# A change to a kernel

A Trainium2 kernel in Tile. Each change is traced through the code before it is run; then its result is given, and at the end why.

## The inputs

From the reference program:

~~~python
kernel_name = 'mk_prb_d2_jaxref_r4_2d12f4'
~~~

The reference program's inputs, by name, type and shape:

~~~text
L0_attn_x: float32 [1, 2048, 512]
L0_attn_Wqkv: float32 [512, 1536]
L0_attn_bqkv: float32 [1536]
L0_attn_Wo: float32 [512, 512]
L0_attn_bo: float32 [512]
L0_ffn_Wg: float32 [2, 512]
L0_ffn_W0a: float32 [1024, 512]
L0_ffn_b0a: float32 [1024]
L0_ffn_W0b: float32 [512, 1024]
L0_ffn_b0b: float32 [512]
L0_ffn_W1a: float32 [1024, 512]
L0_ffn_b1a: float32 [1024]
L0_ffn_W1b: float32 [512, 1024]
L0_ffn_b1b: float32 [512]
L1_attn_log_decay: float32 [16]
L1_attn_Wq: float32 [512, 512]
L1_attn_Wk: float32 [512, 512]
L1_attn_Wv: float32 [512, 512]
L1_attn_Wo: float32 [512, 512]
L1_attn_Wg1: float32 [512, 32]
L1_attn_Wg2: float32 [32, 512]
L1_attn_norm_w: float32 [512]
L1_ffn_w1: float32 [1408, 512]
L1_ffn_w2: float32 [1408, 512]
L1_ffn_w3: float32 [512, 1408]
~~~

## The kernel

This version passes the check below.

~~~python
from contextlib import ExitStack
import concourse.bass as bass
import concourse.tile as tile
from concourse import mybir
from concourse.bass import ds, ts
from concourse.masks import make_identity
from concourse._compat import with_exitstack
F32 = mybir.dt.float32
F32R = mybir.dt.float32r
AF = mybir.ActivationFunctionType
ALU = mybir.AluOpType
AX = mybir.AxisListType
PSUM = bass.MemoryType.PSUM
P = 128
N = 2048
H = 512
KC = H // P
NT = N // P
SB = 512
NSB = N // SB
LB = 256
TPS = SB // P
NH = 16
HD = H // NH
HPG = P // HD
NG = NH // HPG
F0 = 1024
FC0 = F0 // P
F1 = 1408
FC1 = F1 // P
LN_EPS = 1e-5
RMS_EPS = 1e-5
Q_EPS = 1e-8
MASKED = -1e30
SLOPES = [1.0 / 2 ** (k / 2) for k in range(NH)]
@with_exitstack
def block_kernel(
    ctx: ExitStack,
    tc: tile.TileContext,
    x: bass.AP,
    Wqkv: bass.AP,
    bqkv: bass.AP,
    Wo0: bass.AP,
    bo: bass.AP,
    WgT: bass.AP,
    W0aT: bass.AP,
    b0a: bass.AP,
    W0bT: bass.AP,
    b0b: bass.AP,
    W1aT: bass.AP,
    b1a: bass.AP,
    W1bT: bass.AP,
    b1b: bass.AP,
    ld: bass.AP,
    Wq: bass.AP,
    Wk: bass.AP,
    Wv: bass.AP,
    Wo1: bass.AP,
    Wg1: bass.AP,
    Wg2: bass.AP,
    norm_w: bass.AP,
    w1T: bass.AP,
    w2T: bass.AP,
    w3T: bass.AP,
    out: bass.AP,
):
    nc = tc.nc
    ctx.enter_context(nc.allow_non_contiguous_dma(reason="bias and decay vectors laid along partitions"))
    const = ctx.enter_context(tc.tile_pool(name="const", bufs=1))
    resid = ctx.enter_context(tc.tile_pool(name="resid", bufs=1))
    wide = ctx.enter_context(tc.tile_pool(name="wide", bufs=1))
    lnp = ctx.enter_context(tc.tile_pool(name="lnp", bufs=2))
    psa = ctx.enter_context(tc.tile_pool(name="psa", bufs=4, space=PSUM))
    psb = ctx.enter_context(tc.tile_pool(name="psb", bufs=2, space=PSUM))
    psc = ctx.enter_context(tc.tile_pool(name="psc", bufs=2, space=PSUM))
    def ps_a():
        return psa.tile([P, 512], F32, tag="a", name="ps_a")
    def ps_b():
        return psb.tile([P, 512], F32, tag="b", name="ps_b")
    def ps_c():
        return psc.tile([P, 512], F32, tag="c", name="ps_c")
    xr = [resid.tile([P, H], F32, tag=f"x{t}", name=f"x{t}") for t in range(NT)]
    def load_x(tiles):
        for t in tiles:
            nc.sync.dma_start(out=xr[t], in_=x[ts(t, P), :])
    load_x(range(TPS))
    ident = const.tile([P, P], F32, tag="ident", name="ident")
    make_identity(nc, ident)
    neg_half = const.tile([P, NH], F32, tag="neg_half", name="neg_half")
    nc.gpsimd.memset(neg_half, -0.5)
    def columns(ap, n, tag):
        t = const.tile([P, n], F32, tag=tag, name=tag)
        nc.gpsimd.dma_start(out=t, in_=ap.rearrange("(c p) -> p c", p=P))
        return t
    def rows(pool, ap, tag):
        t = pool.tile([P, ap.shape[0]], F32, tag=tag, name=tag)
        nc.gpsimd.dma_start(out=t, in_=ap.partition_broadcast(P))
        return t
    def layernorm_T(t, xT, tl):
        stats = lnp.tile([P, 6], F32, tag="stats", name="stats")
        nc.vector.bn_stats(stats, xr[t])
        mv = lnp.tile([P, 2], F32, tag="mv", name="mv")
        nc.vector.bn_aggr(mv, stats)
        ve = lnp.tile([P, 1], F32, tag="ve", name="ve")
        nc.vector.tensor_scalar(ve, mv[:, 1:2], LN_EPS, None, ALU.add)
        rstd = lnp.tile([P, 1], F32, tag="rstd", name="rstd")
        nc.gpsimd.tensor_tensor(rstd, ve, neg_half[:, 0:1], ALU.pow)
        xn = lnp.tile([P, H], F32, tag="xn", name="xn")
        nc.vector.tensor_scalar(xn, xr[t], mv[:, 0:1], rstd, ALU.subtract, ALU.mult)
        pt = ps_b()
        for c in range(KC):
            nc.tensor.transpose(pt[:, ts(c, P)], xn[:, ts(c, P)], ident)
        nc.scalar.copy(xT[:, :, ts(tl, P)], pt.rearrange("p (c n) -> p c n", c=KC))
    xnT = []
    with tc.tile_pool(name="fw", bufs=1) as fw, tc.tile_pool(name="fh", bufs=1) as fh, tc.tile_pool(
        name="ft", bufs=3
    ) as ft:
        wg = fw.tile([P, KC, 2], F32, tag="wg", name="wg")
        nc.sync.dma_start(out=wg, in_=WgT.rearrange("(c p) e -> p c e", p=P))
        wa, wb = [], []
        for e, (a, b) in enumerate(((W0aT, W0bT), (W1aT, W1bT))):
            at = fw.tile([P, KC, F0], F32, tag=f"wa{e}", name=f"wa{e}")
            for c in range(KC):
                nc.sync.dma_start(out=at[:, c, :], in_=a[ts(c, P), :])
            bt = fw.tile([P, FC0, H], F32, tag=f"wb{e}", name=f"wb{e}")
            for c in range(0, FC0, 2):
                nc.sync.dma_start(
                    out=bt[:, c : c + 2, :], in_=b[ds(c * P, 2 * P), :].rearrange("(c p) h -> p c h", p=P)
                )
            wa.append(at)
            wb.append(bt)
        load_x(range(TPS, NT))
        ba = [columns(b0a, FC0, "b0a"), columns(b1a, FC0, "b1a")]
        bb = [rows(fw, b0b, "b0b"), rows(fw, b1b, "b1b")]
        bo_r = rows(fw, bo, "bo")
        for sb in range(NSB):
            xT = wide.tile([P, KC, SB], F32, tag=f"w{sb}", name=f"xnT{sb}")
            xnT.append(xT)
            masks = []
            for tl in range(TPS):
                t = sb * TPS + tl
                layernorm_T(t, xT, tl)
                nc.gpsimd.tensor_tensor(xr[t], xr[t], bo_r, ALU.add)
                pg = ps_b()
                for c in range(KC):
                    nc.tensor.matmul(
                        pg[:, 0:2], xT[:, c, ts(tl, P)], wg[:, c, :], start=(c == 0), stop=(c == KC - 1)
                    )
                lg = ft.tile([P, 2], F32, tag="lg", name="lg", bufs=2)
                nc.vector.tensor_copy(lg, pg[:, 0:2])
                mk = ft.tile([P, 2], F32, tag=f"mk{tl}", name="mk", bufs=2)
                nc.vector.tensor_tensor(mk[:, 0:1], lg[:, 0:1], lg[:, 1:2], ALU.is_ge)
                nc.vector.tensor_scalar(mk[:, 1:2], mk[:, 0:1], -1.0, 1.0, ALU.mult, ALU.add)
                masks.append(mk)
            for e in range(2):
                hT = fh.tile([P, FC0, SB], F32, tag=f"h{e}", name=f"hT{e}")
                for f in range(FC0):
                    ph = ps_a()
                    for c in range(KC):
                        nc.tensor.matmul(
                            ph, wa[e][:, c, ts(f, P)], xT[:, c, :], start=(c == 0), stop=(c == KC - 1)
                        )
                    if e == 0:
                        nc.scalar.activation(hT[:, f, :], ph, AF.Gelu, bias=ba[0][:, f : f + 1])
                    else:
                        nc.vector.tensor_scalar(hT[:, f, :], ph, ba[1][:, f : f + 1], 0.0, ALU.add, ALU.max)
                for tl in range(TPS):
                    t = sb * TPS + tl
                    po = ps_c()
                    for f in range(FC0):
                        nc.tensor.matmul(
                            po, hT[:, f, ts(tl, P)], wb[e][:, f, :], start=(f == 0), stop=(f == FC0 - 1)
                        )
                    oe = ft.tile([P, H], F32, tag="oe", name="oe")
                    nc.vector.tensor_tensor(oe, po, bb[e], ALU.add)
                    nc.vector.scalar_tensor_tensor(
                        xr[t], oe, masks[tl][:, e : e + 1], xr[t], ALU.mult, ALU.add
                    )
    with tc.tile_pool(name="ac", bufs=1) as ac, tc.tile_pool(name="aw", bufs=2) as aw, tc.tile_pool(
        name="aq", bufs=1
    ) as aq, tc.tile_pool(name="ab", bufs=1) as ab, tc.tile_pool(name="asr", bufs=6) as asr, tc.tile_pool(
        name="apt", bufs=4
    ) as apt, tc.tile_pool(name="asm", bufs=6) as asm:
        bqk = columns(bqkv[0 : 2 * H], 2 * NG, "bqk")
        bv = rows(ac, bqkv[2 * H : 3 * H], "bv")
        scale = float(1.0 / HD**0.5)
        for g in range(NG):
            w3 = aw.tile([P, KC, 3, P], F32, tag="wqkv", name="wqkv", bufs=1)
            for k in range(3):
                nc.sync.dma_start(
                    out=w3[:, :, k, :],
                    in_=Wqkv[:, ds(k * H + g * P, P)].rearrange("(c p) e -> p c e", p=P),
                )
            wo = aw.tile([P, H], F32, tag="wo", name="wo")
            nc.sync.dma_start(out=wo, in_=Wo0[ts(g, P), :])
            qT = aq.tile([P, N], F32, tag="qT", name="qT")
            kT = aq.tile([P, N], F32, tag="kT", name="kT")
            v = aq.tile([P, NT, P], F32, tag="v", name="v")
            for sb in range(NSB):
                pq = ps_a()
                for c in range(KC):
                    nc.tensor.matmul(pq, w3[:, c, 0, :], xnT[sb][:, c, :], start=(c == 0), stop=(c == KC - 1))
                nc.vector.tensor_scalar(qT[:, ts(sb, SB)], pq, bqk[:, g : g + 1], scale, ALU.add, ALU.mult)
                pk = ps_a()
                for c in range(KC):
                    nc.tensor.matmul(pk, w3[:, c, 1, :], xnT[sb][:, c, :], start=(c == 0), stop=(c == KC - 1))
                nc.scalar.activation(kT[:, ts(sb, SB)], pk, AF.Identity, bias=bqk[:, NG + g : NG + g + 1])
                pv = ps_a()
                for tl in range(TPS):
                    for c in range(KC):
                        nc.tensor.matmul(
                            pv[:, ts(tl, P)],
                            xnT[sb][:, c, ts(tl, P)],
                            w3[:, c, 2, :],
                            start=(c == 0),
                            stop=(c == KC - 1),
                        )
                nc.vector.tensor_tensor(
                    v[:, ts(sb, TPS), :],
                    pv.rearrange("p (t e) -> p t e", t=TPS),
                    bv[:, ts(g, P)].unsqueeze(1).to_broadcast([P, TPS, P]),
                    ALU.add,
                )
            bias = []
            for hh in range(HPG):
                bt = ab.tile([P, N], F32, tag=f"bias{hh}", name=f"bias{hh}")
                nc.gpsimd.iota(
                    bt, pattern=[[1, N]], base=P - N, channel_multiplier=-1, allow_small_or_imprecise_dtypes=True
                )
                nc.gpsimd.affine_select(
                    out=bt[:, N - P :],
                    in_=bt[:, N - P :],
                    pattern=[[-1, P]],
                    compare_op=ALU.is_ge,
                    fill=MASKED,
                    base=0,
                    channel_multiplier=1,
                )
                nc.vector.tensor_scalar(bt, bt, SLOPES[g * HPG + hh], None, ALU.mult)
                bias.append(bt)
            def scores(ib, heads):
                nj = ib + 1
                nch = (nj + 3) // 4
                off = N - nj * P
                srow = [asr.tile([P, N], F32, tag="srow", name="srow") for _ in heads]
                mx = [asm.tile([P, 4], F32, tag="mx", name="mx") for _ in heads]
                for ch in range(nch):
                    w = min(512, nj * P - ch * 512)
                    cols = ds(ch * 512, w)
                    pss = []
                    for hh in heads:
                        hp = ds(hh * HD, HD)
                        ps = ps_a()
                        nc.tensor.matmul(ps[:, 0:w], qT[hp, ts(ib, P)], kT[hp, cols], start=True, stop=True)
                        pss.append(ps)
                    for i, hh in enumerate(heads):
                        nc.vector.tensor_tensor_reduce(
                            out=srow[i][:, cols],
                            in0=pss[i][:, 0:w],
                            in1=bias[hh][:, ds(off + ch * 512, w)],
                            scale=1.0,
                            scalar=-3e38,
                            op0=ALU.add,
                            op1=ALU.max,
                            accum_out=mx[i][:, ch : ch + 1],
                        )
                for i in range(len(heads)):
                    nm = asm.tile([P, 1], F32, tag="nm", name="nm")
                    nc.vector.tensor_reduce(nm, mx[i][:, 0:nch], AX.X, ALU.max, negate=True)
                    den = asm.tile([P, 1], F32, tag="den", name="den")
                    row = srow[i][:, 0 : nj * P]
                    nc.scalar.activation(row, row, AF.Exp, bias=nm, accum_out=den)
                    rden = asm.tile([P, 1], F32, tag="rden", name="rden")
                    nc.vector.reciprocal(rden, den)
                    nc.vector.tensor_scalar(row, row, rden, None, ALU.mult)
                return srow
            def values(ib, heads, srow, po):
                nj = ib + 1
                for q4 in range((nj + 3) // 4):
                    nb = min(4, nj - q4 * 4)
                    pTs = []
                    for i in range(len(heads)):
                        pt = ps_b()
                        for k in range(nb):
                            nc.tensor.transpose(pt[:, ts(k, P)], srow[i][:, ts(q4 * 4 + k, P)], ident)
                        pT = apt.tile([P, 512], F32, tag="pT", name="pT")
                        if i == 0:
                            nc.scalar.copy(pT[:, 0 : nb * P], pt[:, 0 : nb * P])
                        else:
                            nc.vector.tensor_copy(pT[:, 0 : nb * P], pt[:, 0 : nb * P])
                        pTs.append(pT)
                    for k in range(nb):
                        jb = q4 * 4 + k
                        for i, hh in enumerate(heads):
                            hp = ds(hh * HD, HD)
                            nc.tensor.matmul(
                                po[hp, 0:P], v[:, jb, hp], pTs[i][:, ts(k, P)], start=(jb == 0), stop=(jb == ib)
                            )
            def project(ib, po):
                aoT = asm.tile([P, P], F32, tag="aoT", name="aoT", bufs=2)
                nc.scalar.copy(aoT, po[:, 0:P])
                py = ps_c()
                nc.tensor.matmul(py, aoT, wo, start=True, stop=True)
                nc.vector.tensor_tensor(xr[ib], py, xr[ib], ALU.add)
            units = [(ib, pair) for ib in range(NT) for pair in range(HPG // 2)]
            ready = scores(0, (0, 1))
            for n, (ib, pair) in enumerate(units):
                now = ready
                if n + 1 < len(units):
                    nib, npair = units[n + 1]
                    ready = scores(nib, (2 * npair, 2 * npair + 1))
                if pair == 0:
                    po = ps_c()
                values(ib, (2 * pair, 2 * pair + 1), now, po)
                if pair == HPG // 2 - 1:
                    project(ib, po)
    wproj = []
    for i, wsrc in enumerate((Wq, Wk, Wv, Wo1)):
        wt = wide.tile([P, KC, H], F32, tag=f"w{i}", name=f"wproj{i}")
        nc.sync.dma_start(out=wt, in_=wsrc.rearrange("(c p) e -> p c e", p=P))
        wproj.append(wt)
    wq, wk, wv, wo = wproj
    wg1 = const.tile([P, KC, HD], F32, tag="wg1", name="wg1")
    nc.sync.dma_start(out=wg1, in_=Wg1.rearrange("(c p) e -> p c e", p=P))
    wg2 = const.tile([HD, H], F32, tag="wg2", name="wg2")
    nc.sync.dma_start(out=wg2, in_=Wg2)
    nw = columns(norm_w, KC, "nw")
    for c in range(KC):
        nc.vector.tensor_scalar(wo[:, c, :], wo[:, c, :], nw[:, c : c + 1], None, ALU.mult)
    w123p = ctx.enter_context(tc.tile_pool(name="w123", bufs=1))
    xn2p = ctx.enter_context(tc.tile_pool(name="xn2", bufs=1))
    ones = const.tile([P, P], F32, tag="ones", name="ones")
    nc.gpsimd.memset(ones, 1.0)
    def quantize(wsrc, m, per, pool, raw, tag):
        n = wsrc.shape[0] // P
        wq = pool.tile([P, n, m], F32R, tag=tag, name=tag)
        parts = [(c, min(per, n - c)) for c in range(0, n, per)]
        sums = raw.tile([P, len(parts)], F32, tag="sums", name="sums")
        def stream(c, k):
            wr = raw.tile([P, per, m], F32, tag="raw", name="raw", bufs=2)
            nc.sync.dma_start(
                out=wr[:, 0:k, :], in_=wsrc[ds(c * P, k * P), :].rearrange("(c p) h -> p c h", p=P)
            )
            return wr
        for i, (c, k) in enumerate(parts):
            wr = stream(c, k)
            nc.vector.tensor_reduce(
                sums[:, i : i + 1],
                wr[:, 0:k, :].rearrange("p c h -> p (c h)"),
                AX.X,
                ALU.add,
                apply_absolute_value=True,
            )
        col = raw.tile([P, 1], F32, tag="col", name="col")
        nc.vector.tensor_reduce(col, sums, AX.X, ALU.add)
        pz = ps_b()
        nc.tensor.matmul(pz[:, 0:1], ones, col, start=True, stop=True)
        cut = raw.tile([P, 2], F32, tag="cut", name="cut")
        nc.vector.tensor_scalar(cut[:, 0:1], pz[:, 0:1], 1.0 / (H * F1), Q_EPS, ALU.mult, ALU.add)
        nc.vector.tensor_scalar(cut[:, 1:2], cut[:, 0:1], -0.5, None, ALU.mult)
        nc.vector.tensor_scalar(cut[:, 0:1], cut[:, 0:1], 0.5, None, ALU.mult)
        for c, k in parts:
            wr = stream(c, k)
            q = wq[:, c : c + k, :]
            nc.vector.tensor_scalar(q, wr[:, 0:k, :], cut[:, 1:2], None, ALU.is_lt)
            nc.vector.scalar_tensor_tensor(q, wr[:, 0:k, :], cut[:, 0:1], q, ALU.is_gt, ALU.subtract)
        return wq
    with tc.tile_pool(name="lc", bufs=1) as lc, tc.tile_pool(name="lq", bufs=1) as lq, tc.tile_pool(
        name="lt", bufs=2
    ) as lt:
        ldr = rows(lc, ld, "ldr")
        ldc = lc.tile([P, NG], F32, tag="ldc", name="ldc")
        ld_hg = ld.rearrange("(g hh) -> hh g", hh=HPG)
        for hh in range(HPG):
            nc.gpsimd.dma_start(out=ldc[ts(hh, HD), :], in_=ld_hg[hh].partition_broadcast(HD))
        diff = lc.tile([P, P], F32, tag="diff", name="diff")
        nc.gpsimd.iota(
            diff, pattern=[[1, P]], base=0, channel_multiplier=-1, allow_small_or_imprecise_dtypes=True
        )
        nc.vector.tensor_scalar(diff, diff, 0.0, None, ALU.max)
        dT = lc.tile([P, HPG, NG, P], F32, tag="dT", name="dT")
        for h in range(NH):
            dst = dT[:, h % HPG, h // HPG, :]
            nc.scalar.activation(dst, diff, AF.Exp, scale=ldr[:, h : h + 1])
            nc.gpsimd.affine_select(
                out=dst, in_=dst, pattern=[[1, P]], compare_op=ALU.is_ge, fill=0.0, base=0, channel_multiplier=-1
            )
        cp1 = lc.tile([P, P], F32, tag="cp1", name="cp1")
        nc.gpsimd.iota(
            cp1, pattern=[[1, P]], base=1, channel_multiplier=0, allow_small_or_imprecise_dtypes=True
        )
        qdec = lc.tile([P, NG, P], F32, tag="qdec", name="qdec")
        for g in range(NG):
            nc.scalar.activation(qdec[:, g, :], cp1, AF.Exp, scale=ldc[:, g : g + 1])
        rest = lc.tile([P, 1], F32, tag="rest", name="rest")
        nc.gpsimd.iota(
            rest, pattern=[[1, 1]], base=P - 1, channel_multiplier=-1, allow_small_or_imprecise_dtypes=True
        )
        kdec = lc.tile([P, NH], F32, tag="kdec", name="kdec")
        nc.scalar.activation(kdec, ldr, AF.Exp, scale=rest)
        cdec = lc.tile([P, NG], F32, tag="cdec", name="cdec")
        nc.scalar.activation(cdec, ldc, AF.Exp, scale=float(P))
        own = lc.tile([P, P], F32, tag="own", name="own")
        nc.gpsimd.memset(own, 0.0)
        for hh in range(HPG):
            nc.gpsimd.memset(own[ts(hh, HD), ts(hh, HD)], 1.0)
        rms_eps = lc.tile([P, 1], F32, tag="rms_eps", name="rms_eps")
        nc.gpsimd.memset(rms_eps, RMS_EPS)
        S = lc.tile([P, NG, P], F32, tag="S", name="S")
        nc.gpsimd.memset(S, 0.0)
        xn2T = []
        for lb in range(N // LB):
            sb, base = lb * LB // SB, lb * LB % SB
            if base == 0:
                xn2T.append(xn2p.tile([P, KC, SB], F32, tag=f"xn2{sb}", name=f"xn2T{sb}"))
            xT = xn2T[sb][:, :, ds(base, LB)]
            for tl in range(LB // P):
                layernorm_T(lb * LB // P + tl, xT, tl)
            if lb == 2:
                w1 = quantize(w1T, F1, 1, w123p, lc, "w1")
            qT = lq.tile([P, NG, LB], F32, tag="qT", name="qT")
            kT = lq.tile([P, NG, LB], F32, tag="kT", name="kT")
            for dst, w in ((qT, wq), (kT, wk)):
                for g in range(NG):
                    pp = ps_a()
                    for c in range(KC):
                        nc.tensor.matmul(
                            pp[:, 0:LB], w[:, c, ts(g, P)], xT[:, c, :], start=(c == 0), stop=(c == KC - 1)
                        )
                    nc.scalar.activation(dst[:, g, :], pp[:, 0:LB], AF.Silu)
            v = lq.tile([P, LB // P, H], F32, tag="v", name="v")
            for tl in range(LB // P):
                pp = ps_a()
                for c in range(KC):
                    nc.tensor.matmul(pp, xT[:, c, ts(tl, P)], wv[:, c, :], start=(c == 0), stop=(c == KC - 1))
                nc.scalar.activation(v[:, tl, :], pp, AF.Silu)
            pg1 = ps_a()
            for c in range(KC):
                nc.tensor.matmul(pg1[0:HD, 0:LB], wg1[:, c, :], xT[:, c, :], start=(c == 0), stop=(c == KC - 1))
            g1T = lq.tile([HD, LB], F32, tag="g1T", name="g1T")
            nc.vector.tensor_copy(g1T, pg1[0:HD, 0:LB])
            sg = lq.tile([P, NG, LB], F32, tag="sg", name="sg")
            for g in range(NG):
                pp = ps_a()
                nc.tensor.matmul(pp[:, 0:LB], wg2[:, ts(g, P)], g1T, start=True, stop=True)
                nc.scalar.activation(sg[:, g, :], pp[:, 0:LB], AF.Sigmoid)
            for tl in range(LB // P):
                t = lb * LB // P + tl
                tok = ts(tl, P)
                qd = lt.tile([P, NG, P], F32, tag="qd", name="qd")
                nc.gpsimd.tensor_tensor(qd, qT[:, :, tok], qdec, ALU.mult)
                pk = ps_b()
                for g in range(NG):
                    nc.tensor.transpose(pk[:, ts(g, P)], kT[:, g, tok], ident)
                kd = lt.tile([P, H], F32, tag="kd", name="kd")
                nc.vector.tensor_tensor(
                    kd.rearrange("p (h d) -> p h d", h=NH),
                    pk.rearrange("p (h d) -> p h d", h=NH),
                    kdec.unsqueeze(2).to_broadcast([P, NH, HD]),
                    ALU.mult,
                )
                pss = [ps_a() for _ in range(HPG)]
                for g in range(NG):
                    for hh in range(HPG):
                        hp = ds(hh * HD, HD)
                        nc.tensor.matmul(
                            pss[hh][:, ts(g, P)], kT[hp, g, tok], qT[hp, g, tok], start=True, stop=True
                        )
                sT = []
                for hh in range(HPG):
                    st = lt.tile([P, NG, P], F32, tag=f"sT{hh}", name=f"sT{hh}", bufs=1)
                    nc.vector.tensor_tensor(
                        st, pss[hh].rearrange("p (g c) -> p g c", g=NG), dT[:, hh, :, :], ALU.mult
                    )
                    sT.append(st)
                po = ps_c()
                for g in range(NG):
                    nc.tensor.matmul(po[:, ts(g, P)], S[:, g, :], qd[:, g, :], start=True, stop=False)
                    for hh in range(HPG):
                        nc.tensor.matmul(
                            po[ts(hh, HD), ts(g, P)],
                            v[:, tl, ds(g * P + hh * HD, HD)],
                            sT[hh][:, g, :],
                            start=False,
                            stop=True,
                        )
                if t < NT - 1:
                    pkv = ps_b()
                    for g in range(NG):
                        nc.tensor.matmul(
                            pkv[:, ts(g, P)], kd[:, ts(g, P)], v[:, tl, ts(g, P)], start=True, stop=True
                        )
                    kv = lt.tile([P, NG, P], F32, tag="kv", name="kv")
                    nc.vector.tensor_tensor(
                        kv,
                        pkv.rearrange("p (g e) -> p g e", g=NG),
                        own.unsqueeze(1).to_broadcast([P, NG, P]),
                        ALU.mult,
                    )
                    for g in range(NG):
                        nc.vector.scalar_tensor_tensor(
                            S[:, g, :], S[:, g, :], cdec[:, g : g + 1], kv[:, g, :], ALU.mult, ALU.add
                        )
                og = lt.tile([P, NG, P], F32, tag="og", name="og")
                nc.vector.tensor_tensor(og, po.rearrange("p (g c) -> p g c", g=NG), sg[:, :, tok], ALU.mult)
                sq = lt.tile([P, H], F32, tag="sq", name="sq", bufs=1)
                ogf = og.rearrange("p g c -> p (g c)")
                nc.gpsimd.tensor_tensor(sq, ogf, ogf, ALU.mult)
                pm = ps_b()
                nc.tensor.matmul(pm, own, sq, start=True, stop=True)
                rms = lt.tile([P, H], F32, tag="rms", name="rms", bufs=1)
                nc.scalar.activation(rms, pm, AF.Sqrt, bias=rms_eps, scale=1.0 / HD)
                nc.vector.reciprocal(rms, rms)
                onT = lt.tile([P, NG, P], F32, tag="onT", name="onT")
                nc.vector.tensor_tensor(onT.rearrange("p g c -> p (g c)"), ogf, rms, ALU.mult)
                py = ps_c()
                for c in range(KC):
                    nc.tensor.matmul(py, onT[:, c, :], wo[:, c, :], start=(c == 0), stop=(c == KC - 1))
                nc.vector.tensor_tensor(xr[t], py, xr[t], ALU.add)
    with tc.tile_pool(name="bc", bufs=1) as bc, tc.tile_pool(name="bh", bufs=1) as bh, tc.tile_pool(
        name="bt", bufs=2
    ) as btp:
        w2 = quantize(w2T, F1, 1, bc, btp, "w2")
        w3 = quantize(w3T, H, 3, bc, btp, "w3")
        for sb in range(NSB):
            xs = [
                wide.tile([P, KC, SB], F32R, tag=f"w{2 * (sb % 2) + i}", name=f"xs{i}{sb}") for i in range(2)
            ]
            nc.gpsimd.tensor_copy(xs[0], xn2T[sb])
            nc.vector.tensor_tensor(xs[1], xn2T[sb], xs[0], ALU.subtract)
            py = [ps_c(), ps_c(), ps_b(), ps_b()]
            def outputs(f, hid):
                for tl in range(TPS):
                    for i in range(2):
                        nc.tensor.matmul(
                            py[tl],
                            hid[i][:, ts(tl, P)],
                            w3[:, f, :],
                            start=(f == 0 and i == 0),
                            stop=(f == FC1 - 1 and i == 1),
                        )
            before = None
            for f in range(FC1):
                p1 = ps_a()
                p2 = ps_a()
                for pp, w in ((p1, w1), (p2, w2)):
                    for c in range(KC):
                        for i in range(2):
                            nc.tensor.matmul(
                                pp,
                                w[:, c, ts(f, P)],
                                xs[i][:, c, :],
                                start=(c == 0 and i == 0),
                                stop=(c == KC - 1 and i == 1),
                            )
                s1 = btp.tile([P, SB], F32, tag="s1", name="s1")
                nc.scalar.activation(s1, p1, AF.Sigmoid)
                hf = btp.tile([P, SB], F32, tag="hf", name="hf")
                nc.vector.tensor_tensor(hf, p2, s1, ALU.mult)
                hid = [bh.tile([P, SB], F32R, tag=f"hid{i}", name=f"hid{i}", bufs=3) for i in range(2)]
                nc.scalar.copy(hid[0], hf)
                nc.vector.tensor_tensor(hid[1], hf, hid[0], ALU.subtract)
                if before is not None:
                    outputs(f - 1, before)
                before = hid
            outputs(FC1 - 1, before)
            for tl in range(TPS):
                t = sb * TPS + tl
                yo = btp.tile([P, H], F32, tag="yo", name="yo")
                nc.vector.tensor_tensor(yo, py[tl], xr[t], ALU.add)
                nc.sync.dma_start(out=out[ts(t, P), :], in_=yo)
_INS = [
    ("L0_attn_x", False),
    ("L0_attn_Wqkv", False),
    ("L0_attn_bqkv", False),
    ("L0_attn_Wo", False),
    ("L0_attn_bo", False),
    ("L0_ffn_Wg", True),
    ("L0_ffn_W0a", True),
    ("L0_ffn_b0a", False),
    ("L0_ffn_W0b", True),
    ("L0_ffn_b0b", False),
    ("L0_ffn_W1a", True),
    ("L0_ffn_b1a", False),
    ("L0_ffn_W1b", True),
    ("L0_ffn_b1b", False),
    ("L1_attn_log_decay", False),
    ("L1_attn_Wq", False),
    ("L1_attn_Wk", False),
    ("L1_attn_Wv", False),
    ("L1_attn_Wo", False),
    ("L1_attn_Wg1", False),
    ("L1_attn_Wg2", False),
    ("L1_attn_norm_w", False),
    ("L1_ffn_w1", True),
    ("L1_ffn_w2", True),
    ("L1_ffn_w3", True),
]
def kernel(**inputs):
    import numpy as _np
    import concourse.bacc as _bacc
    import concourse.tile as _tile
    from concourse import mybir as _mybir
    from concourse.bass_utils import run_bass_kernel_spmd as _run
    nc = _bacc.Bacc("TRN2", target_bir_lowering=False, num_devices=1)
    arrays, args = {}, []
    for name, transposed in _INS:
        a = _np.asarray(inputs[name])
        if name == "L0_attn_x":
            a = a.reshape(N, H)
        a = _np.ascontiguousarray(a.T if transposed else a)
        arrays[f"in_{name}_dram"] = a
        args.append(nc.dram_tensor(f"in_{name}_dram", a.shape, _mybir.dt.from_np(a.dtype), kind="ExternalInput").ap())
    args.append(nc.dram_tensor("out_0_dram", (N, H), F32, kind="ExternalOutput").ap())
    with _tile.TileContext(nc) as tc:
        block_kernel(tc, *args)
    r = _run(nc, [arrays], core_ids=[0])
    return r.results[0]["out_0_dram"].reshape(1, N, H)
~~~

## The check

Each version is built for the chip and then run in the instruction-level simulator with its race detector on. The run must end, and the outputs must be finite and agree with the reference within bounds. A version can fail by a data race, a semaphore race, a deadlock, NaN or inf, wrong values, a read of memory that it has not written, or a refusal by the build. The simulator fills memory that was never written with NaN and refuses most reads of bytes that still belong to an earlier tile. Tile gives a tile its slot at its first write; tiles of one tag take their slots in the order in which the code first writes them, while other ready work may be reordered; a deadlock over slots is found when the kernel is built. The race detector takes semaphore waits and drains, with what follows from them, as order. Queue order serves between TensorE's matmuls and transposes, except in the row-tile case below; on another engine it does not order a compute instruction's write after an earlier compute instruction's read, whatever the distance. It also counts as data races, when nothing orders them, two engines on one PSUM bank and 32-partition quadrant, reads included; two matmuls from different row tiles of one tiling mode into one bank and quadrant; and two Pool instructions in which different Q7 cores both read or both write the same 16 partitions, the cores being counted from each operand's start partition. A wait on an engine's compute instruction covers its earlier compute instructions. Most reads of SBUF or PSUM bytes last written under another tensor's name are refused, padding included.

## Change 1, to the kernel above

~~~diff
--- before.py
+++ after.py
@@ -176,35 +176,120 @@
                     nc.vector.scalar_tensor_tensor(
                         xr[t], oe, masks[tl][:, e : e + 1], xr[t], ALU.mult, ALU.add
                     )
-    with tc.tile_pool(name="ac", bufs=1) as ac, tc.tile_pool(name="aw", bufs=2) as aw, tc.tile_pool(
-        name="aq", bufs=1
-    ) as aq, tc.tile_pool(name="ab", bufs=1) as ab, tc.tile_pool(name="asr", bufs=6) as asr, tc.tile_pool(
-        name="apt", bufs=4
-    ) as apt, tc.tile_pool(name="asm", bufs=6) as asm:
+    with tc.tile_pool(name="ac", bufs=1) as ac, tc.tile_pool(name="aw", bufs=1) as aw, tc.tile_pool(
+        name="ast", bufs=1
+    ) as ast, tc.tile_pool(name="apt", bufs=8) as apt, tc.tile_pool(name="asm", bufs=2) as asm:
         bqk = columns(bqkv[0 : 2 * H], 2 * NG, "bqk")
         bv = rows(ac, bqkv[2 * H : 3 * H], "bv")
         scale = float(1.0 / HD**0.5)
-        for g in range(NG):
-            w3 = aw.tile([P, KC, 3, P], F32, tag="wqkv", name="wqkv", bufs=1)
+        TW = SB + P
+        dist = ac.tile([P, TW], F32, tag="dist", name="dist")
+        nc.gpsimd.iota(
+            dist, pattern=[[1, TW]], base=0, channel_multiplier=-1, allow_small_or_imprecise_dtypes=True
+        )
+        nc.gpsimd.affine_select(
+            out=dist[:, SB:],
+            in_=dist[:, SB:],
+            pattern=[[-1, P]],
+            compare_op=ALU.is_ge,
+            fill=MASKED,
+            base=0,
+            channel_multiplier=1,
+        )
+        miss = ac.tile([P, TPS, 4], F32, tag="miss", name="miss")
+        nc.gpsimd.iota(
+            miss[:, :, 0:3],
+            pattern=[[0, TPS], [SB, 3]],
+            base=-3 * SB - SB // 2,
+            channel_multiplier=1,
+            allow_small_or_imprecise_dtypes=True,
+        )
+        nc.gpsimd.iota(
+            miss[:, :, 3:4],
+            pattern=[[P, TPS], [0, 1]],
+            base=-SB - SB // 2,
+            channel_multiplier=1,
+            allow_small_or_imprecise_dtypes=True,
+        )
+        kpos = ac.tile([P, NT], F32, tag="kpos", name="kpos")
+        nc.gpsimd.iota(
+            kpos,
+            pattern=[[P, NT]],
+            base=-12 * P - SB // 2,
+            channel_multiplier=1,
+            allow_small_or_imprecise_dtypes=True,
+        )
+        kbias = ac.tile([P, NH, NT], F32, tag="kbias", name="kbias")
+        for h in range(NH):
+            nc.vector.tensor_scalar(kbias[:, h, :], kpos, SLOPES[h], None, ALU.mult)
+        pick32 = ac.tile([P, HPG, P], F32, tag="pick32", name="pick32")
+        nc.gpsimd.memset(pick32, 0.0)
+        for base in (0, -HPG):
+            nc.gpsimd.affine_select(
+                out=pick32,
+                in_=pick32,
+                pattern=[[-1, HPG], [0, P]],
+                compare_op=ALU.not_equal,
+                fill=1.0,
+                base=base,
+                channel_multiplier=1,
+            )
+        pick = ac.tile([P, HPG, P], F32R, tag="pick", name="pick")
+        nc.vector.tensor_copy(pick, pick32)
+        mq = ac.tile([P, TPS, P], F32, tag="mq", name="mq")
+        nc.gpsimd.memset(mq, 0.0)
+        group = {}
+        unit = {}
+        def open_group(g):
+            w3 = aw.tile([P, KC, 3, P], F32, tag="wqkv", name="wqkv")
             for k in range(3):
                 nc.sync.dma_start(
                     out=w3[:, :, k, :],
                     in_=Wqkv[:, ds(k * H + g * P, P)].rearrange("(c p) e -> p c e", p=P),
                 )
             wo = aw.tile([P, H], F32, tag="wo", name="wo")
-            nc.sync.dma_start(out=wo, in_=Wo0[ts(g, P), :])
-            qT = aq.tile([P, N], F32, tag="qT", name="qT")
-            kT = aq.tile([P, N], F32, tag="kT", name="kT")
-            v = aq.tile([P, NT, P], F32, tag="v", name="v")
-            for sb in range(NSB):
-                pq = ps_a()
-                for c in range(KC):
-                    nc.tensor.matmul(pq, w3[:, c, 0, :], xnT[sb][:, c, :], start=(c == 0), stop=(c == KC - 1))
-                nc.vector.tensor_scalar(qT[:, ts(sb, SB)], pq, bqk[:, g : g + 1], scale, ALU.add, ALU.mult)
-                pk = ps_a()
-                for c in range(KC):
-                    nc.tensor.matmul(pk, w3[:, c, 1, :], xnT[sb][:, c, :], start=(c == 0), stop=(c == KC - 1))
-                nc.scalar.activation(kT[:, ts(sb, SB)], pk, AF.Identity, bias=bqk[:, NG + g : NG + g + 1])
+            for k, hh in enumerate((0, 2, 1, 3)):
+                nc.sync.dma_start(out=wo[ts(k, HD), :], in_=Wo0[ds(g * P + hh * HD, HD), :])
+            bias, gone = [], ac.tile([P, HPG, TPS, 4], F32, tag="gone", name="gone", bufs=2)
+            for hh in range(HPG):
+                slope = SLOPES[g * HPG + hh] / scale
+                bt = ac.tile([P, TW], F32, tag=f"bias{hh}", name=f"bias{hh}")
+                nc.vector.tensor_scalar(bt, dist, slope, None, ALU.mult)
+                nc.vector.tensor_scalar(gone[:, hh], miss, slope, None, ALU.mult)
+                bias.append(bt)
+            group[g] = {"w3": w3, "wo": wo, "bias": bias, "gone": gone, "K": {}, "v": {}}
+        def project(g, sb):
+            gr = group[g]
+            w3 = gr["w3"]
+            def stack(k, pp):
+                b = bqk[:, k * NG + g : k * NG + g + 1]
+                hi = ast.tile([P, SB], F32R, tag=f"hi{k}", name=f"hi{k}")
+                nc.scalar.activation(hi, pp, AF.Identity, bias=b)
+                lo = ast.tile([P, SB], F32R, tag=f"lo{k}", name=f"lo{k}")
+                nc.vector.scalar_tensor_tensor(lo, pp, b, hi, ALU.add, ALU.subtract)
+                st = ast.tile(
+                    [P, HPG, SB], F32R, tag=f"st{k}", name=("Qs", "Ks")[k], bufs=(2, 5)[k]
+                )
+                for r, half in enumerate(((hi, hi, lo, lo), (hi, lo, hi, lo))[k]):
+                    for hh in range(HPG):
+                        nc.sync.dma_start(
+                            out=st[ts(r, HD), hh, :].bitcast(F32), in_=half[ts(hh, HD), :].bitcast(F32)
+                        )
+                return st
+            def qk(k):
+                def step():
+                    pp = ps_a()
+                    for c in range(KC):
+                        nc.tensor.matmul(
+                            pp, w3[:, c, k, :], xnT[sb][:, c, :], start=(c == 0), stop=(c == KC - 1)
+                        )
+                    st = stack(k, pp)
+                    if k == 0:
+                        unit[g, sb] = {"Q": st}
+                    else:
+                        gr["K"][sb] = st
+                return step
+            def values():
                 pv = ps_a()
                 for tl in range(TPS):
                     for c in range(KC):
@@ -215,105 +300,176 @@
                             start=(c == 0),
                             stop=(c == KC - 1),
                         )
-                nc.vector.tensor_tensor(
-                    v[:, ts(sb, TPS), :],
-                    pv.rearrange("p (t e) -> p t e", t=TPS),
-                    bv[:, ts(g, P)].unsqueeze(1).to_broadcast([P, TPS, P]),
-                    ALU.add,
-                )
-            bias = []
-            for hh in range(HPG):
-                bt = ab.tile([P, N], F32, tag=f"bias{hh}", name=f"bias{hh}")
-                nc.gpsimd.iota(
-                    bt, pattern=[[1, N]], base=P - N, channel_multiplier=-1, allow_small_or_imprecise_dtypes=True
-                )
-                nc.gpsimd.affine_select(
-                    out=bt[:, N - P :],
-                    in_=bt[:, N - P :],
-                    pattern=[[-1, P]],
-                    compare_op=ALU.is_ge,
-                    fill=MASKED,
-                    base=0,
-                    channel_multiplier=1,
-                )
-                nc.vector.tensor_scalar(bt, bt, SLOPES[g * HPG + hh], None, ALU.mult)
-                bias.append(bt)
-            def scores(ib, heads):
-                nj = ib + 1
-                nch = (nj + 3) // 4
-                off = N - nj * P
-                srow = [asr.tile([P, N], F32, tag="srow", name="srow") for _ in heads]
-                mx = [asm.tile([P, 4], F32, tag="mx", name="mx") for _ in heads]
-                for ch in range(nch):
-                    w = min(512, nj * P - ch * 512)
-                    cols = ds(ch * 512, w)
-                    pss = []
-                    for hh in heads:
-                        hp = ds(hh * HD, HD)
-                        ps = ps_a()
-                        nc.tensor.matmul(ps[:, 0:w], qT[hp, ts(ib, P)], kT[hp, cols], start=True, stop=True)
-                        pss.append(ps)
-                    for i, hh in enumerate(heads):
-                        nc.vector.tensor_tensor_reduce(
-                            out=srow[i][:, cols],
-                            in0=pss[i][:, 0:w],
-                            in1=bias[hh][:, ds(off + ch * 512, w)],
-                            scale=1.0,
-                            scalar=-3e38,
-                            op0=ALU.add,
-                            op1=ALU.max,
-                            accum_out=mx[i][:, ch : ch + 1],
-                        )
-                for i in range(len(heads)):
-                    nm = asm.tile([P, 1], F32, tag="nm", name="nm")
-                    nc.vector.tensor_reduce(nm, mx[i][:, 0:nch], AX.X, ALU.max, negate=True)
-                    den = asm.tile([P, 1], F32, tag="den", name="den")
-                    row = srow[i][:, 0 : nj * P]
-                    nc.scalar.activation(row, row, AF.Exp, bias=nm, accum_out=den)
-                    rden = asm.tile([P, 1], F32, tag="rden", name="rden")
-                    nc.vector.reciprocal(rden, den)
-                    nc.vector.tensor_scalar(row, row, rden, None, ALU.mult)
-                return srow
-            def values(ib, heads, srow, po):
-                nj = ib + 1
-                for q4 in range((nj + 3) // 4):
-                    nb = min(4, nj - q4 * 4)
-                    pTs = []
-                    for i in range(len(heads)):
-                        pt = ps_b()
-                        for k in range(nb):
-                            nc.tensor.transpose(pt[:, ts(k, P)], srow[i][:, ts(q4 * 4 + k, P)], ident)
-                        pT = apt.tile([P, 512], F32, tag="pT", name="pT")
-                        if i == 0:
-                            nc.scalar.copy(pT[:, 0 : nb * P], pt[:, 0 : nb * P])
-                        else:
-                            nc.vector.tensor_copy(pT[:, 0 : nb * P], pt[:, 0 : nb * P])
-                        pTs.append(pT)
-                    for k in range(nb):
-                        jb = q4 * 4 + k
-                        for i, hh in enumerate(heads):
-                            hp = ds(hh * HD, HD)
-                            nc.tensor.matmul(
-                                po[hp, 0:P], v[:, jb, hp], pTs[i][:, ts(k, P)], start=(jb == 0), stop=(jb == ib)
-                            )
-            def project(ib, po):
-                aoT = asm.tile([P, P], F32, tag="aoT", name="aoT", bufs=2)
-                nc.scalar.copy(aoT, po[:, 0:P])
-                py = ps_c()
-                nc.tensor.matmul(py, aoT, wo, start=True, stop=True)
-                nc.vector.tensor_tensor(xr[ib], py, xr[ib], ALU.add)
-            units = [(ib, pair) for ib in range(NT) for pair in range(HPG // 2)]
-            ready = scores(0, (0, 1))
-            for n, (ib, pair) in enumerate(units):
-                now = ready
-                if n + 1 < len(units):
-                    nib, npair = units[n + 1]
-                    ready = scores(nib, (2 * npair, 2 * npair + 1))
-                if pair == 0:
-                    po = ps_c()
-                values(ib, (2 * pair, 2 * pair + 1), now, po)
-                if pair == HPG // 2 - 1:
-                    project(ib, po)
+                v = ast.tile([P, TPS, 2, 3, HD], F32, tag="v", name="v", bufs=5)
+                nc.gpsimd.memset(v[:, :, :, 1, :], 1.0)
+                for half in range(2):
+                    nc.vector.tensor_tensor(
+                        v[:, :, :, 2 * half, :],
+                        pv.rearrange("p (t h d) -> p t h d", t=TPS, h=HPG)[:, :, 2 * half : 2 * half + 2, :],
+                        bv[:, ds(g * P + half * 2 * HD, 2 * HD)]
+                        .rearrange("p (h d) -> p h d", h=2)
+                        .unsqueeze(1)
+                        .to_broadcast([P, TPS, 2, HD]),
+                        ALU.add,
+                    )
+                gr["v"][sb] = v
+            return [qk(1), qk(0), values]
+        def maxima(g, sb):
+            un, gr = unit[g, sb], group[g]
+            mx = asm.tile([P, HPG, TPS, 4], F32, tag="mx", name="mx")
+            def one(hh, il, ch):
+                def step():
+                    w = SB if ch < sb else (il + 1) * P
+                    off = 0 if ch < sb else TW - w
+                    ps = ps_a()
+                    nc.tensor.matmul(
+                        ps[:, 0:w], un["Q"][:, hh, ts(il, P)], gr["K"][ch][:, hh, 0:w], start=True, stop=True
+                    )
+                    junk = asm.tile([P, SB], F32, tag="junk", name="junk", bufs=1)
+                    c = 3 - sb + ch
+                    nc.vector.tensor_tensor_reduce(
+                        out=junk[:, 0:w],
+                        in0=ps[:, 0:w],
+                        in1=gr["bias"][hh][:, ds(off, w)],
+                        scale=1.0,
+                        scalar=-3e38,
+                        op0=ALU.add,
+                        op1=ALU.max,
+                        accum_out=mx[:, hh, il, c : c + 1],
+                    )
+                return step
+            def close():
+                lo = 3 - sb
+                nc.vector.tensor_tensor(mx[:, :, :, lo:], mx[:, :, :, lo:], gr["gone"][:, :, :, lo:], ALU.add)
+                nm = asm.tile([P, HPG, TPS], F32, tag="nm", name="nm")
+                nc.vector.tensor_reduce(nm, mx[:, :, :, lo:], AX.X, ALU.max, negate=True)
+                nh = asm.tile([P, HPG, TPS], F32R, tag="nh", name="nh")
+                nc.vector.tensor_copy(nh, nm)
+                for half in range(2):
+                    dst = mq[:, :, half * HPG : (half + 1) * HPG].rearrange("p t h -> p h t")
+                    if half == 0:
+                        nc.vector.tensor_copy(dst, nh)
+                    else:
+                        nc.vector.tensor_tensor(dst, nm, nh, ALU.subtract)
+                pm = ps_a()
+                for il in range(TPS):
+                    nc.tensor.transpose(pm[:, ts(il, P)], mq[:, il, :], ident)
+                mr = asm.tile([P, SB], F32R, tag="mr", name="mr")
+                nc.scalar.copy(mr, pm)
+                un["mr"] = mr
+            steps = [one(hh, il, ch) for ch in range(sb + 1) for hh in range(HPG) for il in range(TPS)]
+            return steps + [close]
+        def attend(g, sb):
+            un, gr = unit[g, sb], group[g]
+            nj = TPS * (sb + 1)
+            pT = {}
+            po = []
+            def expo(jb, hh):
+                def step():
+                    r = max(0, jb - TPS * sb)
+                    cols = ds(r * P, SB - r * P)
+                    ps = ps_b()
+                    nc.tensor.matmul(
+                        ps[:, cols],
+                        gr["K"][jb // TPS][:, hh, ts(jb % TPS, P)],
+                        un["Q"][:, hh, cols],
+                        start=True,
+                        stop=False,
+                    )
+                    nc.tensor.matmul(ps[:, cols], pick[:, hh, :], un["mr"][:, cols], start=False, stop=True)
+                    pt = apt.tile([P, SB], F32, tag="pT", name="pT")
+                    rel = jb - TPS * sb + 12
+                    nc.scalar.activation(
+                        pt[:, cols],
+                        ps[:, cols],
+                        AF.Exp,
+                        bias=kbias[:, g * HPG + hh, rel : rel + 1],
+                        scale=scale,
+                    )
+                    if jb >= TPS * sb:
+                        nc.gpsimd.affine_select(
+                            out=pt[:, ts(r, P)],
+                            in_=pt[:, ts(r, P)],
+                            pattern=[[1, P]],
+                            compare_op=ALU.is_ge,
+                            fill=0.0,
+                            base=0,
+                            channel_multiplier=-1,
+                        )
+                    pT[jb, hh] = pt
+                return step
+            def weigh(jb):
+                def step():
+                    if jb == 0:
+                        po.extend([ps_c(), ps_c()])
+                    r = max(0, jb - TPS * sb)
+                    cols = ds(r * P, SB - r * P)
+                    v = gr["v"][jb // TPS][:, jb % TPS].rearrange("p b k d -> p (b k d)")
+                    for hh, at in enumerate((0, 3 * HD, HD, 4 * HD)):
+                        nc.tensor.matmul(
+                            po[hh // 2][ds(64 * (hh % 2), 64), cols],
+                            v[:, ds(at, 2 * HD)],
+                            pT.pop((jb, hh))[:, cols],
+                            start=(jb == 0),
+                            stop=(jb == nj - 1),
+                        )
+                return step
+            def norm():
+                den = asm.tile([P, SB], F32, tag="den", name="den", bufs=1)
+                rows_of = ((0, 0, HD), (1, HD, 0), (0, 2 * HD, 3 * HD), (1, 3 * HD, 2 * HD))
+                for bank, at, sums in rows_of:
+                    nc.scalar.copy(den[ds(at, HD), :], po[bank][ds(sums, HD), :])
+                nc.vector.reciprocal(den, den)
+                aoT = asm.tile([P, SB], F32, tag="aoT", name="aoT", bufs=1)
+                for bank, at, _ in rows_of:
+                    nc.vector.tensor_tensor(
+                        aoT[ds(at, HD), :], po[bank][ds(at, HD), :], den[ds(at, HD), :], ALU.mult
+                    )
+                un["aoT"] = aoT
+            def out_proj(il):
+                def step():
+                    t = sb * TPS + il
+                    py = ps_a()
+                    nc.tensor.matmul(py, un["aoT"][:, ts(il, P)], gr["wo"], start=True, stop=True)
+                    nc.vector.tensor_tensor(xr[t], py, xr[t], ALU.add)
+                return step
+            steps = []
+            for jb in range(nj):
+                steps += [expo(jb, hh) for hh in range(HPG)]
+                if jb:
+                    steps.append(weigh(jb - 1))
+            steps += [weigh(nj - 1), norm]
+            return steps, [out_proj(il) for il in range(TPS)]
+        units = [(g, sb) for g in range(NG) for sb in range(NSB)]
+        def prepare(n):
+            g, sb = units[n]
+            if sb == 0:
+                open_group(g)
+            for s in project(g, sb):
+                yield s
+            for s in maxima(g, sb):
+                yield s
+        for s in prepare(0):
+            s()
+        late = []
+        for n, (g, sb) in enumerate(units):
+            steps, tail = attend(g, sb)
+            other = prepare(n + 1) if n + 1 < len(units) else iter(())
+            n_other = 3 + 16 * (units[n + 1][1] + 1) + 1 if n + 1 < len(units) else 0
+            todo = late
+            done = 0
+            for i, s in enumerate(steps):
+                s()
+                if i >= 4 and todo:
+                    todo.pop(0)()
+                while done < n_other * (i + 1) // len(steps):
+                    next(other)()
+                    done += 1
+            for s in other:
+                s()
+            late = todo + tail
+        for s in late:
+            s()
     wproj = []
     for i, wsrc in enumerate((Wq, Wk, Wv, Wo1)):
         wt = wide.tile([P, KC, H], F32, tag=f"w{i}", name=f"wproj{i}")
~~~

### Trace

1. The diff, hunk by hunk.
 - The attention pools become `ac`, `aw` (bufs 1), `ast`, `apt` (8) and `asm` (2). `aq`, `ab` and `asr` go.
 - New constants are `dist`, `miss`, `kpos`, `kbias`, `pick32`, `pick` and `mq`.
 - `open_group` loads `wqkv` and `wo` (row order 0,2,1,3) and builds `bias{hh}` and `gone`.
 - `project` builds float32r stacks `st0` (2 slots) and `st1` (5) by DMA, and `v` (5) with ones columns.
 - `maxima` uses `ps_a`, `mx`, `nm`, `nh` and `mr`.
 - `attend` uses `ps_b` for transposed scores, `ps_c` for `po`, `pT`, `den` and `aoT`. The output projection uses `ps_a`.
 - A driver interleaves unit n with the preparation of unit n+1.

2. Does SBUF fit? Bytes per partition, with small tiles padded to 32:
 - const 3776, resid 32768, wide 32768, lnp 4352: 73664.
 - `ac`: 2048+2560+64+64+1024+2048+2048+2048+512+10240 = 22656.
 - `aw`: 8192.
 - `ast`: 8192+16384+40960+15360 = 80896.
 - `apt`: 16384.
 - `asm`: 512+128+128+4096+3·2048 = 11008.
 - The total is 212800. The Trainium skill's SBUF page gives 224 less 16 KiB usable, 212992. It fits. PSUM stays at 4+2+2 banks.

3. Do the slots cycle?
 - `st1` and `v`: while `attend(g,3)` runs, four of group g and one of g+1 are live, five in all. `(g+1,1)` is prepared during `attend(g+1,0)`, after the readers of `(g,0)`'s slot.
 - `pT`: four from jb, four from jb+1, then `weigh(jb)` pops four, so eight suffice.
 - `po` takes both `ps_c` slots from `weigh(0)` to `norm`; nothing else there uses `ps_c`.
 - `mr` and `st0` hold two units each.

4. Can `wo` with one slot deadlock? `open_group(g+1)` is reached at step i=4 of the 81 steps of `attend(g,3)`, while `out_proj` of `(g,3)` is written later. The new `wo` DMA therefore waits for later code. That code needs `aoT` of `(g,3)` and a `ps_a` slot behind `project` and `maxima` of `(g+1,0)`. Those need `w3`, `bias`, `K` and `Q`, none of them the new `wo`. Ready work passes the waiting DMA, so no cycle is formed. `wqkv` and `bias` of g had their last readers in preparation of `(g,3)`, already issued.

5. Does the generator count match? `n_other` is 3 + 16(sb+1) + 1. `project` returns 3 steps and `maxima` 16(sb+1) plus `close`. `maxima` is called only after `qk(0)` has stored `unit[g, sb]`. Four late steps are popped at i = 4..7, and the shortest unit has 21 steps. It matches.

6. Do the stacks multiply rightly? Q rows are hi,hi,lo,lo and K rows hi,lo,hi,lo, so all four products are summed over 128 rows. The DMAs are bitcast to F32 on both sides, so no cast is asked of the sync queue; `hi` and `lo` were written as F32R by ScalarE and VectorE. Whether a builder rule follows the rounding through a DMA is not shown.

7. Are the biases consistent?
 - `maxima`, ch<sb: `dist` gives jl−p, and `gone` adds 512(c−3)−256+p. With c−3 = ch−sb the sum is j−512sb−256.
 - Diagonal, il=2: w=384, off=256, jl+256−p; `miss` adds −512−256+p+256. The sum is jl−256, the same form.
 - `kpos` at rel=jb−4sb+12 gives 128(jb−4sb)−256+p, equal again.
 - The columns `lo:` read from `mx` are exactly those written.
 - `pick` has ones at rows h and h+4, so its matmul adds both parts of −max. The dropped i term is constant per query.

8. Are value columns and heads matched? Flattened `v` is head0, ones, head2, head1, ones, head3. Offsets 0, 96, 32, 128 give [h0,1], [h1,1], [1,h2], [1,h3]. `rows_of` places heads 0,2,1,3 in `aoT`, as `wo` is loaded. Each accumulation starts at jb=0 over all 512 columns, on two quadrants of its own, and narrower later blocks add. As the PSUM page says, a starting matmul clears only the bank and the quadrants written, so the two 64-row groups in a bank do not disturb each other.

9. Are engines and memories legal? `norm` copies 32-row blocks out of PSUM on ScalarE, then VectorE reads one PSUM and one SBUF input starting in the same quadrant. Reciprocal needs every copy, so the ScalarE reads precede the VectorE reads. Pool touches only SBUF. `mq` is zeroed once, and its columns 0..7 are rewritten under Tile's tracking.

10. Does the exponential stay finite? The removed code added MASKED before `AF.Exp`. Now `nc.scalar.activation(pt[:, cols], ps[:, cols], AF.Exp, ...)` runs over the whole diagonal block, and `nc.gpsimd.affine_select(... fill=0.0 ...)` cuts j>i afterwards. The subtracted maximum covers j≤i only.
 - Unit g=0, sb=0, jb=0, hh=0: slope 1. Key p=127 and query 0 have j−i=127. The row maximum for query 0 is its own diagonal score, so the exponent is 127 plus a score difference.
 - fp32 exp overflows above about 88.7, so this is inf unless scores differ by some −38. Scores of layer-normalised inputs are ordinarily a few units.
 - Middle trip, sb=2, jb=9: r=1, the same triangle, inf again for keys far above the query. Head 1, slope 0.707, reaches about 90, at the edge. Head 15, slope 0.0055, never gets there.

11. Is that inf closed? The select replaces precisely p>c by 0.0 before `weigh` reads `pt`, so the output would not see it if the select copies rather than multiplies. The value is still written by ScalarE and read by Pool, so a finite check on the way meets it in the first unit. The printed lines contain no clamp before the exponent.

12. Weighing. Space, slots, indices, layouts and order close on their lines. What remains is the overflow of step 10, present on every schedule in the steep heads. It is masked before the output, so the forecast depends on whether an inf on the way counts. The forecast is that an inf on the way is caught first; failing that, the version would pass on the select that follows.

Verdict before the run: it produces NaN or inf (chance of passing: 50 in 100).

### Result

The version produced NaN or inf.

~~~text
NonfiniteError: dt.float32@ps_b_1603_set:[[512, 128], [1, 512]]_acted has 771 nonfinite elements, 1.17645263671875%
~~~

## Trying a fix

Step 10 found it. The 771 nonfinite elements, 1.176% of a 128 by 512 `ps_b` tile, fit its slope-1 triangle: differences of 89 to 127 make 780 pairs. The causal mask must enter `ps` before `AF.Exp`; its tile needs room, so `pick32` shares `junk`'s slot.

~~~diff
--- before.py
+++ after.py
@@ -223,5 +223,5 @@
         for h in range(NH):
             nc.vector.tensor_scalar(kbias[:, h, :], kpos, SLOPES[h], None, ALU.mult)
-        pick32 = ac.tile([P, HPG, P], F32, tag="pick32", name="pick32")
+        pick32 = asm.tile([P, HPG, P], F32, tag="junk", name="pick32", bufs=1)
         nc.gpsimd.memset(pick32, 0.0)
         for base in (0, -HPG):
@@ -239,4 +239,15 @@
         mq = ac.tile([P, TPS, P], F32, tag="mq", name="mq")
         nc.gpsimd.memset(mq, 0.0)
+        causal = ac.tile([P, P], F32, tag="causal", name="causal")
+        nc.gpsimd.memset(causal, 0.0)
+        nc.gpsimd.affine_select(
+            out=causal,
+            in_=causal,
+            pattern=[[1, P]],
+            compare_op=ALU.is_ge,
+            fill=MASKED,
+            base=0,
+            channel_multiplier=-1,
+        )
         group = {}
         unit = {}
@@ -377,4 +388,6 @@
                         stop=False,
                     )
+                    if jb >= TPS * sb:
+                        nc.tensor.matmul(ps[:, ts(r, P)], ident, causal, start=False, stop=False)
                     nc.tensor.matmul(ps[:, cols], pick[:, hh, :], un["mr"][:, cols], start=False, stop=True)
                     pt = apt.tile([P, SB], F32, tag="pT", name="pT")
@@ -387,14 +400,4 @@
                         scale=scale,
                     )
-                    if jb >= TPS * sb:
-                        nc.gpsimd.affine_select(
-                            out=pt[:, ts(r, P)],
-                            in_=pt[:, ts(r, P)],
-                            pattern=[[1, P]],
-                            compare_op=ALU.is_ge,
-                            fill=0.0,
-                            base=0,
-                            channel_multiplier=-1,
-                        )
                     pT[jb, hh] = pt
                 return step
~~~

The identity matmul adds -1e30 exactly where key p exceeds query c, so the exponential gives 0.0 there and the later select is not needed. Allowed entries gain zero. Moving `pick32` frees 2048 bytes and `causal` takes 512, for a total of 211264. `junk` is first written after `pick` is copied. The run stopped in an exponential, so a fault in later units, `norm` or the float32r stacks may still show. Chance of passing: 77 in 100.

The patched version passed the check.

The pass confirms that masking before `AF.Exp` cures the fault, and that steps 6, 8 and 9 raise nothing that the check refuses; the patched version was not run on a chip. It gives up the Pool select for one more matmul per diagonal block and head. "must enter `ps` before `AF.Exp`" is too strong: a cap on `ps` before the exponential also bounds it, if it is no lower than each key's largest allowed value and low enough that `AF.Exp` stays finite, and if the select after it is kept; no run tested that. No run tested the `pick32` move alone.

## Why change 1 failed

A nonfinite result of an activation is an error to this check, even where a later instruction overwrites it; the rule comes from the message. Before the change, MASKED in `bias` reached the scores ahead of `AF.Exp`, and the maximum was taken over the same masked row.

By the code, a chip's inf would be replaced with `fill=0.0` before `weigh`, so likely only the checker objects.

The trace in hindsight. The forecast was right, and steps 10 and 11 decided it: the overflow is there, and the select comes after the write. The byte total of 212800, the 81 and 21 step counts and the slopes recount correctly. The result settles step 12's doubt, since this inf on the way counts. The run also reached the simulator, so the build accepted the F32R bitcast DMAs of step 6 and found no slot cycle of the kind step 4 asked about. Step 10's "ordinarily a few units" was a guess about the data; the message agrees with it. The patched version keeps the stacks, slots and step order of steps 3 to 9, and its pass bears them out.

To carry over. When a causal mask is moved from before an exponential to after it, bound the exponent of the masked entries too: a maximum taken over allowed keys does not cap them, and a later fill leaves the overflow in place on the way.
